# A change to a kernel

A Trainium2 kernel in raw Bass. Each change is traced through the code before it is run; then its result is given, and at the end why.

## The inputs

From the reference program:

~~~python
kernel_name = 'mk_decoder_preln_d1_seqx_r8_6e1b73'
~~~

The reference program's inputs, by name, type and shape:

~~~text
x: float32 [8, 128, 512]
ctx_4096: float32 [8, 128, 512]
itok_BxS2_0_2047: int32 [8, 128]
L0_attn_Wq_down: float32 [512, 64]
L0_attn_Wq_up: float32 [64, 512]
L0_attn_Wq_rope: float32 [512, 8192]
L0_attn_Wkv_down: float32 [512, 64]
L0_attn_Wk_up: float32 [64, 512]
L0_attn_Wv_up: float32 [64, 512]
L0_attn_Wk_rope: float32 [512, 64]
L0_attn_Wo: float32 [512, 512]
L0_xattn_Wq: float32 [512, 512]
L0_xattn_Wk: float32 [512, 128]
L0_xattn_Wv: float32 [512, 128]
L0_xattn_Wo: float32 [512, 512]
L0_ffn_gate_w: float32 [8, 512]
L0_ffn_base_w: float32 [512, 512]
L0_ffn_base_b: float32 [512]
L0_ffn_lora_A: float32 [8, 16, 512]
L0_ffn_lora_B: float32 [8, 512, 16]
~~~

## The kernel

This version passes the check below. Parts that the changes do not touch are left out, as marked.

~~~python
import math
from collections import namedtuple
from contextlib import ExitStack
import concourse.bass as bass
from concourse import mybir
F32 = mybir.dt.float32
F16 = mybir.dt.float16
I32 = mybir.dt.int32
ALU = mybir.AluOpType
ACT = mybir.ActivationFunctionType
AX = mybir.AxisListType
P = 128
B, S, DM = 8, 128, 512
TOK = B * S
KT = DM // P
HALF = TOK // 2
EPS = 1e-5
WS = 256.0
H, HD, RD, LAT = 128, 4, 64, 64
GH = 4
NG = H // GH
HT = H // KT
GW = GH * RD
CR = 3 * HD
CROW = RD
MROW = RD + GH * CR
MS = 16.0
PSC = 64.0
ATT_SCALE = float(HD + RD) ** -0.5
VC = HD + 1
XH, NKV, XD_, THETA = 32, 8, 16, 10000.0
REP = XH // NKV
HF = XD_ // 2
XT_H = P // XD_
XS = float(XD_) ** -0.5
XVC = XD_ + 1
KW = NKV * XD_
XROW = P // 2
X3 = 3 * XD_
UQ, UC = XT_H // 2, XT_H // 2 + XT_H // REP
NU = B * KT
TWO_PI = (6.28125, 0.0019340515136718750, 1.2556659146e-06)
MAGIC = 1.5 * 2 ** 23
E, R, SCALING = 8, 16, 2.0
# ... lines 45 to 51 stand in the diff
Job = namedtuple("Job", "g t n r p s k w")
def job(h):
    if h < LATE:
        g, t, k = h // 2, h % 2, h // 2 % 2
    else:
        g = G0 + h - LATE if h < TURN else NG - 1 - (h - TURN)
        t, k = h // TURN, (0, 2, 1, 3)[h % 4]
    return Job(g, t, h, h // 2, h // 2 % 2, h % 2, k, g % 2)
def ago(g, par, t, d):
    if isinstance(g, int):
        return job(2 * g + t - d) if 0 <= 2 * g + t - d < NH else None
    back = (d - t + 1) // 2
    r, p, t = (g - back if back else g), (par + back) % 2, (t - d) % 2
    return Job(r, t, 2 * r + t, r, p, t, p, p)
def later(n, first):
    return not isinstance(n, int) or n >= first
BY_DVE = range(LATE - 3, TURN - 4)
def pool_lows(n, b):
    return 4 * n + b + 1 - (sum((m, 3) <= (n, b) for m in BY_DVE) if isinstance(n, int) else 0)
def dve_lows(n):
    return sum(m <= n for m in BY_DVE)
def shares(h):
    return [(T, h - (16 * T + 26)) for T in range(KT - 1) if 0 <= h - (16 * T + 26) < B]
def build(nc, x, ctxT, pos, wdkr, wup, wqr, wo, xwq, xwkv, xwo, bw, ag, lb, bb, out):
    es = ExitStack()
    with es:
        def sem(name):
            return es.enter_context(nc.semaphore(name))
        top = [(nc.sbuf_base + 63) // 64 * 64]
        size = {F32: 4, F16: 2, I32: 4}
        def sb(name, shape, dt=F32):
            n = size[dt]
            for s in shape[1:]:
# ... lines 85 to 125 left out
        before = sb("before", [P, E, E])
# ... lines 127 to 132 left out
        W16 = sb("W16", [P, 2, 2, KT, GW], F16)
        Wh, Wl = W16[:, :, 0], W16[:, :, 1]
# ... lines 135 to 184 left out
        xvz = sb("xvz", [P, B, NKV, 32])
# ... lines 186 to 233 left out
        OD = nc.dram_tensor("head_outputs", [NG, GH * VC, GH, B, S], F32, kind="Internal").ap()
        WD = nc.dram_tensor("wqr_parts", [LG, P, 2, KT, GW], F16, kind="Internal").ap()
# ... lines 236 to 246 left out
        s_ws = sem("w_split")
        s_vg = sem("vg_ready")
        s_q, s_qh, s_ql = sem("q_ready"), sem("q_high"), sem("q_low")
# ... lines 250 to 261 left out
        s_wst, s_wr = sem("w_stored"), sem("w_back")
# ... lines 263 to 277 left out
        s_xvz, s_ow, s_bk = sem("xv_zeros"), sem("xo_copied"), sem("xo_turned")
# ... lines 279 to 291 left out
        FIRST, LAST = -2 * KT, (B + 3) * KT - 3
# ... lines 293 to 316 left out
        def looped(eng, half, first, last):
            with eng.Fori(0, (last - first + 1) // 2) as i:
                for g, par in ((2 * i + first, 1), (2 * i + first + 1, 0)):
                    for t in range(2):
                        half(g, par, t)
        def spelled(half, first, last):
            for g in range(first, last + 1):
                for t in range(2):
                    half(g, g % 2, t)
        def reached(g, first, behind=0):
            return not isinstance(g, int) or first <= g < NG + behind
        @block.sync
        def _(sp):
# ... lines 330 to 347 left out
            def contents(g, par):
                if not isinstance(g, int) or g >= 2:
                    sp.wait_ge(s_b, 8 * (g - 1))
                for j in range(GH):
                    r = CROW + CR * j
                    sp.dma_start(QC[r:r + CR, par, :, j, :], YD[bass.ds(g * GH + j, 1)].rearrange("h r k -> (h r) k")
                                 ).then_inc(s_y[par], 16)
                sp.dma_start(KC[CROW:MROW, par, :], XD[bass.ds(g * GH, GH)].rearrange("h r k -> (h r) k")
                             ).then_inc(s_y[par], 16)
            def late_contents(j):
                sp.wait_ge(s_b, 4 * (j.n - 3))
                sl = slice(j.t * HALF, (j.t + 1) * HALF)
                for i in range(GH):
                    r = CROW + CR * i
                    sp.dma_start(QC[r:r + CR, j.p, j.s, i, :], YD[j.g * GH + i, :, sl]).then_inc(s_yl[j.n % 4], 16)
                if j.k >= 2:
                    sp.wait_ge(s_kc, 4)
                sp.dma_start(kc(j.k)[CROW:MROW, sl], XD[j.g * GH:(j.g + 1) * GH, :, sl].rearrange("h r k -> (h r) k")
                             ).then_inc(s_yl[j.n % 4], 16)
            def q_again(j):
                sp.wait_ge(s_qh, 4 * j.n + 4)
                sp.dma_start(QS[RD:P, j.p, j.s], QC[0:RD, j.p, j.s]).then_inc(s_qd[j.s], 16)
            def maxima(j):
                sp.wait_ge(s_me, j.n + 1)
                sp.dma_start(QC[MROW:MROW + 1, j.p, j.s], mT[:, j.s, :]).then_inc(s_md[j.s], 16)
            def outputs(j):
                sp.wait_ge(s_oe, j.n + 1)
                for b in range(4):
                    sp.dma_start(OD[bass.ds(j.g, 1), :, :, 4 * j.t + b, :].rearrange("a r j q -> (a r) j q"),
                                 OS[32 * b:32 * b + GH * VC, j.s, :]).then_inc(s_od[j.s], 16)
            def w_in(g, par):
                sp.dma_start(Wraw[:, par], wqr[bass.ds(g, 1)].rearrange("a p k n -> (a p) k n")).then_inc(s_w[par], 16)
            def half(g, par, t):
                J = lambda d: ago(g, par, t, d)
                if J(2):
# ... lines 383 to 389 stand in the diff
                if J(4):
# ... lines 391 to 408 stand in the diff
                sl = slice(x0 * S, x1 * S)
                sums = src[:, VC * j + HD:VC * (j + 1), j, sl].to_broadcast([QG, HD, (x1 - x0) * S])
                sp.dma_start(U[rows, T, sl], src[:, VC * j:VC * j + HD, j, sl]).then_inc(done, 16)
                sp.dma_start(SU[rows, sl], sums).then_inc(done, 16)
            def quarter(T, j):
                for t in range(2):
                    sp.wait_ge(s_od[t], 64 * (T + 1) * QG)
                if T >= 1:
                    sp.wait_ge(s_un, B * T)
                gather(T, j, 0, B, s_ud[T])
            def half_quarter(t, j):
                for s in range(2):
                    sp.wait_ge(s_od[s], 64 * (NG if t else (TURN + 1 - s) // 2))
                sp.wait_ge(s_un, B * (KT - 2) + B // 2 * (t + 1))
                gather(KT - 1, j, t * B // 2, (t + 1) * B // 2, s_ue if t else s_ud[KT - 1])
            store(0)
            sp.wait_ge(s_yx[0], 16 * 6)
            sp.wait_ge(s_zero, 3)
            contents(0, 0)
            sp.wait_ge(s_ws, 1)
            sp.dma_start(Wraw[:, 0], wqr[2]).then_inc(s_w[0], 16)
            contents(1, 1)
            store(1)
            store(2)
            q_again(job(0))
            spelled(half, 1, 1)
            store(3)
            spelled(half, 2, 2)
            sp.wait_ge(s_yx[3], 16 * 6)
            sp.wait_ge(s_vl, B)
            for g, (t, d, done) in enumerate(((wo_sb, wo, s_wo), (wx_raw, xwq, s_wx), (xwo_sb, xwo, s_ffn), (bw_raw, bw, s_ffn))):
                spelled(half, 3 + g, 3 + g)
                sp.dma_start(t[:], d).then_inc(done, 16)
            for T in range(1, KT):
                sp.wait_ge(s_yx[T], 16 * 6)
            for T in range(KT - 1):
                looped(sp, half, 8 * T + (5 if T else 7), 8 * T + 8)
# ... lines 446 to 451 stand in the diff
            maxima(job(NH - 2))
# ... lines 453 to 462 stand in the diff
            outputs(job(NH - 1))
            for j in range(GH):
                half_quarter(1, j)
            def x_maxima(u):
                sp.wait_ge(s_xme, u + 1)
                for h in range(2):
                    row = XROW * h + X3
                    sp.dma_start(KQ[row:row + 1, u % 4, 0:UQ, :], xmT[REP * h:REP * (h + 1), u % 2, :]).then_inc(s_xmd[u % 2], 16)
            def result(b):
                sp.wait_ge(s_x3, b + 1)
                sp.dma_start(out[b], xs[:, b, :]).then_inc(s_out, 16)
            for u in range(NU):
                x_maxima(u)
                if u % KT == KT - 1 and u // KT >= 3:
                    result(u // KT - 3)
            for b in range(B - 3, B):
                result(b)
            sp.wait_ge(s_out, 16 * B)
        @block.gpsimd
        def _(pool):
            nc.gpsimd.memset(ident[:], 0.0).then_inc(s_pch, 1)
            pool.wait_ge(s_pch, 1)
            nc.gpsimd.affine_select(out=ident[:], in_=ident[:], compare_op=ALU.not_equal, fill=1.0,
                                    base=0, pattern=[[-1, P]], channel_multiplier=1).then_inc(s_id, 1)
            nc.gpsimd.memset(power[:], -0.5)
            nc.gpsimd.memset(xv[:, :, :, XD_], 1.0)
            nc.gpsimd.memset(wscale[:], WS)
            for i in range(HF):
                nc.gpsimd.memset(invf[:, i:i + 1], 1.0 / THETA ** (2 * i / XD_))
            nc.gpsimd.memset(before[:], 1.0).then_inc(s_con, 1)
            pool.wait_ge(s_con, 1)
            nc.gpsimd.affine_select(out=before[:], in_=before[:], compare_op=ALU.is_gt, fill=0.0, base=0,
                                    pattern=[[1, E], [-1, E]], channel_multiplier=0).then_inc(s_con, 1)
# ... lines 496 to 506 left out
            def high(g, par):
                if not isinstance(g, int) or g >= 2:
                    pool.wait_ge(s_q, 4 * (g - 1))
                pool.wait_ge(s_w[par], 8 * (g - par) + 16)
                nc.gpsimd.tensor_tensor(Wh[:, par], Wraw[:, par], wscale[:].to_broadcast([P, KT, GW]), ALU.mult).then_inc(s_pch, 1)
            def rest(g, par):
# ... lines 513 to 515 left out
                nc.gpsimd.tensor_tensor(Wl[:, par], Wraw[:, par], Wh[:, par], ALU.subtract).then_inc(s_ws, 1)
            def values(g, par):
                if not isinstance(g, int) or g >= 2:
# ... lines 519 to 528 left out
            def p_low(j):
                for b in range(3 if isinstance(j.n, int) and j.n in BY_DVE else 4):
                    pool.wait_ge(s_ph, 4 * j.n + b + 1)
                    nc.gpsimd.tensor_tensor(Pl[:, 4 * j.s + b], PR[:, b], Ph[:, 4 * j.s + b], ALU.subtract).then_inc(s_pl, 1)
            def late_rest(g):
                par, n = g % 2, g - G0
# ... lines 535 to 552 left out
            rest(1, 1)
            pool.wait_ge(s_kvl, 1)
            nc.gpsimd.memset(V[:, 0, :, :, HD], 1.0)
            nc.gpsimd.memset(V[:, 1, :, :, HD], 0.0).then_inc(s_zero, 1)
            pool.wait_ge(s_vl, B)
            pool.wait_ge(s_zero, 4)
            values(0, 0)
            pool.wait_ge(s_vg, 1)
            nc.gpsimd.memset(KC2[96:P], MS).then_inc(s_zero, 1)
            pool.wait_ge(s_zero, 5)
            for i in range(2):
                nc.gpsimd.tensor_copy(KC2[0:RD, i, :], KS[0:RD, :]).then_inc(s_kc, 1)
            pool.wait_ge(s_kc, 4)
            def half(g, par, t):
                J = lambda d: ago(g, par, t, d)
                if t == 0:
                    high(g + 1, 1 - par)
                if J(3):
                    if t == 0:
                        p_low(J(3))
                if t == 0:
                    rest(g + 1, 1 - par)
                    if reached(g, 2):
                        values(g - 1, 1 - par)
                if t == 1:
                    p_low(J(3))
            spelled(half, 1, 2)
            looped(pool, half, 3, G0 - 1)
            for h in range(LATE, NH):
                p_low(job(h - 3))
                if h < TURN - 1:
                    late_rest(job(h).g + 1)
                if h == LATE:
# ... lines 586 to 598 stand in the diff
            pool.wait_ge(s_q, 2 * NH)
            nc.gpsimd.memset(kst[:, :, :, :, X3], MS).then_inc(s_kx, 1)
            for n in range(NH - 3, NH):
                p_low(job(n))
            pool.wait_ge(s_kx, 2)
            def inverse(n, b):
                if 0 <= b < B:
                    pool.wait_ge(n_var[n], b + 1)
                    nc.gpsimd.tensor_tensor(rstd[:, n, b:b + 1], rstd[:, n, b:b + 1], power[:], ALU.pow).then_inc(n_sd[n], 1)
            for u in range(FIRST, LAST):
                b, r = (u + 1) // KT, (u + 1) % KT
                if r == 0 and 0 <= b - 2 < B:
                    v = b - 2
                    if v == 0:
                        pool.wait_ge(s_ffn, 80)
                    pool.wait_ge(n_xn[2], v + 1)
                    nc.gpsimd.tensor_tensor(xs[:, v, :], xs[:, v, :], bias[:], ALU.add).then_inc(s_xb, 1)
                if r == 1 and 0 <= b + 1 < B:
                    v = b + 1
                    pool.wait_ge(s_xqp, v + 1)
                    if v == 0:
                        pool.wait_ge(s_b, 4 * NH)
                    if v >= 2:
                        pool.wait_ge(s_xt, KT * (v - 1))
                    q, t = (w.rearrange("p (h d) -> p h d", d=XD_) for w in (qr[:], rt[:, 0]))
                    part = [qst[:, v % 2, :, XD_ * i:XD_ * (i + 1)] for i in range(3)]
                    t1 = rt[:, 1].rearrange("p (h d) -> p h d", d=XD_)
                    nc.gpsimd.tensor_tensor(part[0], t, t1, ALU.add).then_inc(s_qst, 1)
                    nc.gpsimd.tensor_tensor(part[1], t, t1, ALU.add)
                    pool.wait_ge(s_qst, v + 1)
                    pool.wait_ge(s_xqa, v + 1)
                    nc.gpsimd.tensor_tensor(part[2], q, part[0], ALU.subtract).then_inc(s_xqr, 1)
                if r == 2:
# ... lines 632 to 646 left out
        def _(act):
            act.wait_ge(s_wd, 16)
            nc.scalar.activation(wd_h[:], wd_raw[:], ACT.Copy, scale=WS).then_inc(s_wdh, 1)
            def q_high(j, c):
                if c == 0 and later(j.n, 4):
                    act.wait_ge(s_b, 4 * (j.n - 3))
                act.wait_ge(s_q, 2 * j.n + c + 1)
# ... lines 654 to 712 left out
            def exps(j, b):
                act.wait_ge(s_b, 4 * j.n + b + 1)
                if isinstance(j.n, int) and j.n - 1 in BY_DVE and b == 3:
                    act.wait_ge(s_dl, dve_lows(j.n - 1))
                elif later(j.n, 1):
# ... lines 718 to 725 left out
            def late_high(g):
                par = g % 2
                act.wait_ge(s_w[par], 16 * (g // 2 + 1))
                act.wait_ge(s_q, 2 * (LATE + g - 1 - G0))
                if g == NG - 1:
                    act.wait_ge(s_wst, 16)
                nc.scalar.activation(Wh[:, par], Wraw[:, par], ACT.Copy, scale=WS).then_inc(s_wa, 1)
            def half(g, par, t):
# ... lines 734 to 736 left out
                if isinstance(g, int) and LATE <= 2 * g + t < TURN - 1:
# ... lines 738 to 745 left out
            spelled(half, 1, 2)
            looped(act, half, 3, G0 - 1)
            spelled(half, G0, NG - 1)
# ... lines 749 to 754 left out
            act.wait_ge(s_q, 2 * NH)
# ... lines 756 to 789 left out
            for u in range(FIRST, LAST):
# ... lines 791 to 832 left out
        def _(dve):
# ... lines 834 to 855 left out
            def x_stats(half):
                batches = range(half * B // 2, (half + 1) * B // 2)
# ... lines 858 to 951 left out
            def half(g, par, t):
                J = lambda d: ago(g, par, t, d)
                h = 2 * g + t if isinstance(g, int) else None
# ... lines 955 to 957 left out
                    o_out(J(4))
                if h == 2:
                    max_out(job(0))
                if h is not None and 22 <= h < 26:
                    angles(h - 22)
                for b in range(4):
                    row_max(J(1), b)
                    if b == 1 and h is not None:
                        for piece in shares(h):
                            inverse_sums(*piece)
                    if b == 2 and h is not None and h - 3 in BY_DVE:
                        p_low(J(3))
                q_low(J(0), 0)
                if h is not None:
                    for piece in shares(h):
                        apply_sums(*piece)
                max_out(J(1))
            def inverse_sums(T, b):
                sl = slice(b * S, (b + 1) * S)
                dve.wait_ge(s_ud[T], 32 * GH)
                chain[0] += 1
                nc.vector.reciprocal(SU[:, sl], SU[:, sl]).then_inc(s_dch, 1)
            def apply_sums(T, b):
                sl = slice(b * S, (b + 1) * S)
                dve.wait_ge(s_dch, chain[0])
                nc.vector.tensor_tensor(U[:, T, sl], U[:, T, sl], SU[:, sl], ALU.mult).then_inc(s_un, 1)
            def normalise(T, b):
                sl = slice(b * S, (b + 1) * S)
                dve.wait_ge(*((s_ud[T], 32 * GH) if T < KT - 1 or b < B // 2 else (s_ue, 32 * GH)))
                link(nc.vector.reciprocal(SU[:, sl], SU[:, sl]))
                nc.vector.tensor_tensor(U[:, T, sl], U[:, T, sl], SU[:, sl], ALU.mult).then_inc(s_un, 1)
            spelled(half, 1, 2)
            looped(dve, half, 3, 10)
# ... lines 991 to 998 stand in the diff
                if half:
                    dve.wait_ge(s_kvr, 1)
                    dve.wait_ge(s_xqr, 2)
                krt = rt[:].rearrange("p a (b n) -> p a b n", b=B // 2)
                k = krc[:, nb].rearrange("p b h (a f) -> p b (h a) f", a=2)
                pair = krc[:, nb].rearrange("p b h (a f) -> p b h a f", a=2)
                t = krt[:, 0].rearrange("p b (h f) -> p b h f", f=HF)
                turned = krt[:, 1].rearrange("p b (h a f) -> p b h a f", a=2, f=HF)
                nc.vector.tensor_tensor(t, k, cosk[:, nb, None, :].to_broadcast([P, B // 2, 2 * NKV, HF]), ALU.mult)
                for a in range(2):
                    last = nc.vector.tensor_tensor(turned[:, :, :, a, :], pair[:, :, :, 1 - a, :],
                                                   sink[:, nb, a, None, :].to_broadcast([P, B // 2, NKV, HF]), ALU.mult)
                link(last)
                nc.vector.tensor_tensor(krc[:, nb].rearrange("p b h d -> p b (h d)"), krt[:, 0], krt[:, 1], ALU.add
                                        ).then_inc(s_kvr, 1)
            def split_low(n):
                l, w, h = ((Wxl, wx_raw, Wxh), (wol, xwo_sb, woh), (bwl, bw_raw, bwh), (agl, ag_raw, agh))[n]
                dve.wait_ge(s_xh, n + 1)
                nc.vector.scalar_tensor_tensor(l[:], w[:], WS, h[:], ALU.mult, ALU.subtract).then_inc(s_xl, 1)
            def rope_factors():
                dve.wait_ge(s_sc, 1)
                for co, si, f in ((cosq, sinq, XS / WS), (cosk, sink, 1.0)):
                    nc.vector.tensor_scalar(co[:], sincos[:, 1], f, None, ALU.mult)
                    nc.vector.tensor_scalar(si[:, :, 0, :], sincos[:, 0], -f, None, ALU.mult)
                    last = nc.vector.tensor_scalar(si[:, :, 1, :], sincos[:, 0], f, None, ALU.mult)
                link(last)
            def norm_stats(n, b):
                if 0 <= b < B:
                    if n == 1:
                        dve.wait_ge(s_x1, b + 1)
                    link(nc.vector.bn_stats(stats[:, n, :], xs[:, b, :]))
                    link(nc.vector.bn_aggr(mv[:, n, b, :], stats[:, n, :]))
                    nc.vector.tensor_scalar(rstd[:, n, b:b + 1], mv[:, n, b, 1:2], EPS, None, ALU.add).then_inc(n_var[n], 1)
# ... lines 1032 to 1050 left out
            def x_outputs(u):
# ... lines 1052 to 1059 left out
                for i in range(2):
                    last = nc.vector.tensor_tensor(to[:, :, i], o[:, i, :, :, 0:XD_],
                                                   by[:, :, i, :, None].to_broadcast([P, 2, 2, XD_]), ALU.mult)
                last.then_inc(s_xon, 1)
                dve.wait_ge(s_xon, u + 1)
            def gate_first(b):
                dve.wait_ge(s_ge, b + 1)
                lg = low[:, b % 2, E * R:AG]
                link(nc.vector.tensor_reduce(mx[:], lg, AX.X, ALU.max))
                nc.vector.tensor_scalar(ex[:], lg, mx[:], None, ALU.subtract).then_inc(s_gx, 1)
                one, other = lg[:, :, None].to_broadcast([P, E, E]), lg[:, None, :].to_broadcast([P, E, E])
                nc.vector.tensor_tensor(gt[:], other, one, ALU.is_gt)
                link(nc.vector.tensor_tensor(eq[:], other, one, ALU.is_equal))
                link(nc.vector.tensor_tensor(eq[:], eq[:], before[:], ALU.mult))
                link(nc.vector.tensor_tensor(gt[:], gt[:], eq[:], ALU.add))
                link(nc.vector.tensor_reduce(rank[:], gt[:], AX.X, ALU.add))
            def gate_last(b):
                dve.wait_ge(s_gy, b + 1)
                link(nc.vector.scalar_tensor_tensor(ex[:], rank[:], 1.5, ex[:], ALU.is_lt, ALU.mult))
                link(nc.vector.tensor_reduce(mx[:], ex[:], AX.X, ALU.add))
                link(nc.vector.reciprocal(mx[:], mx[:]))
                link(nc.vector.tensor_scalar(ex[:], ex[:], mx[:], SCALING, ALU.mult, ALU.mult))
                l = low[:, b % 2, 0:E * R].rearrange("p (e r) -> p e r", r=R)
                nc.vector.tensor_tensor(l, l, ex[:, :, None].to_broadcast([P, E, R]), ALU.mult).then_inc(s_lw, 1)
                dve.wait_ge(s_lw, b + 1)
            def x1(v):
                dve.wait_ge(s_o1, v + 1)
                nc.vector.tensor_tensor(xs[:, v, :], xs[:, v, :], PS[:, o1_bank(v), :], ALU.add).then_inc(s_x1, 1)
            o_out(job(NH - 4))
            q_low(job(NH - 1), 1)
            for b in range(4):
                row_max(job(NH - 1), b)
            normalise(KT - 2, 6)
            max_out(job(NH - 1))
            normalise(KT - 2, 7)
# ... lines 1095 to 1100 stand in the diff
            for u in range(FIRST, LAST):
                b, r = (u + 1) // KT, (u + 1) % KT
                if r == 1:
                    norm_low(2, b - 2, bF[0])
                    if 0 <= b - 3 < B:
                        v = b - 3
                        dve.wait_ge(s_f, v + 1)
                        dve.wait_ge(s_xb, v + 1)
                        nc.vector.scalar_tensor_tensor(xs[:, v, :], PS[:, base_bank(v), :], 1 / WS, xs[:, v, :],
                                                       ALU.mult, ALU.add).then_inc(s_x3, 1)
                if r == 2 and 0 <= b - 1 < B:
                    v = b - 1
                    dve.wait_ge(s_oT, v + 1)
                    nc.vector.tensor_tensor(O2l[:, v % 2], PS[:, bF[0], :].rearrange("p (k s) -> p k s", k=KT),
                                            O2h[:, v % 2], ALU.subtract).then_inc(s_oTl, 1)
                if r == 3:
                    norm_low(1, b + 2, bF[0])
                if 0 <= u + 2 < NU:
                    x_max(2 * u + 4)
                    x_max(2 * u + 5)
                if r == 3:
                    if 0 <= b - 1 < B:
                        v = b - 1
                        dve.wait_ge(s_o2, v + 1)
                        nc.vector.scalar_tensor_tensor(xs[:, v, :], PS[:, bF[1], :], 1 / WS, xs[:, v, :],
                                                       ALU.mult, ALU.add).then_inc(s_x2, 1)
                        dve.wait_ge(s_x2, v + 1)
                if 0 <= u - 1 < NU:
                    x_outputs(u - 1)
                if r == 0:
                    norm_rows(2, b - 2)
                    if 0 <= b + 1 < B:
                        v = b + 1
                        dve.wait_ge(s_xq, v + 1)
                        if v >= 1:
                            dve.wait_ge(s_xqr, v)
                        rope(PS[:, bF[0], :], rt, XH, v, cosq, sinq).then_inc(s_xqp, 1)
                        dve.wait_ge(s_xqp, v + 1)
                        if v == 0:
                            dve.wait_ge(s_b, 4 * NH)
                        nc.vector.tensor_tensor(qr[:], rt[:, 0], rt[:, 1], ALU.add).then_inc(s_xqa, 1)
                if r == 1:
                    norm_stats(1, b + 2)
                if r == 2:
                    norm_rows(1, b + 2)
                    if 0 <= b - 2 < B:
                        gate_first(b - 2)
                if r == 3:
                    if b - 1 == B - 1:
                        norm_stats(2, b - 1)
                    if 0 <= b - 2 < B:
# ... lines 1152 to 1159 stand in the diff
                if u == FIRST + 2:
                    normalise(KT - 1, 2)
                    o_out(job(NH - 1))
                if u == FIRST + 3:
                    normalise(KT - 1, 3)
                    x1(2)
                if u == FIRST + 4:
                    x1(3)
                if u == -1:
                    for v in range(B // 2, EARLY):
                        normalise(KT - 1, v)
                    for v in range(B // 2, EARLY):
                        x1(v)
                if u in (1, 2, 3):
                    split_low(u)
                if u in (1, 3):
                    normalise(KT - 1, 6 + u // 2)
                if u == 2:
                    k_rope(1)
                if u in O1_AT:
                    x1(O1_AT[u])
        @block.tensor
        def _(pe):
            mm = nc.tensor.matmul
            def parts(bank, xh, xl, wh, wl, c0, c1, start=True, stop=True):
                for k in range(KT):
                    for n, (xt, wt) in enumerate([(xh, wh), (xh, wl), (xl, wh)]):
                        last = mm(PS[:, bank, 0:c1 - c0], xt[:, k], wt[:, k, c0:c1],
                                  start=(start and k == 0 and n == 0), stop=(stop and k == KT - 1 and n == 2))
                return last
            pe.wait_ge(s_id, 1)
            for b in range(B):
                pe.wait_ge(n_xn[0], b + 1)
                if b >= 4:
                    pe.wait_ge(n_tl[0], b - 3)
                for k in range(KT):
                    last = nc.tensor.transpose(PS[:, bT[b % 4], k * S:(k + 1) * S], xn[:, b, k * P:(k + 1) * P], ident[:])
                last.then_inc(n_tp[0], 1)
            pe.wait_ge(s_wds, 1)
            down = [(wd_h, XTh), (wd_h, XTl), (wd_l, XTh)]
            for t in range(2):
                pe.wait_ge(n_tl[0], 4 * (t + 1))
                for k in range(KT):
                    for n, (wt, xt) in enumerate(down):
                        last = mm(PS[:, 2 + t, :], wt[:, k, 0:2 * LAT], xt[:, k, t * HALF:(t + 1) * HALF],
                                  start=(k == 0 and n == 0), stop=(k == KT - 1 and n == 2))
                last.then_inc(s_c, 1)
            def bank_read(kind, n):
                last, i = seated(kind, n)
                pe.wait_ge({"u": s_ul, "kv": s_kvo, "v": s_vl}[last], i + 1)
            def up_content(i):
                T, w, t, bank = up_item(i)
                if i < 4:
                    pe.wait_ge(s_cl, i + 1)
                else:
                    bank_read("u", i)
                for n, wt in enumerate((up_h, up_l)):
                    last = mm(PS[:, bank, :], wt[:, w, T * P:(T + 1) * P], CS[:, w, t * HALF:(t + 1) * HALF],
                              start=(n == 0), stop=(n == 1))
                last.then_inc(s_u, 1)
            products = sorted(((k, n) for k in range(KT) for n in range(3)), key=lambda x: x[1] == 2)
            def project(j, c, q):
                sl = slice(j.t * HALF, (j.t + 1) * HALF)
                split = isinstance(j.n, int) and LATE < j.n < TURN
# ... lines 1224 to 1231 stand in the diff
                        pe.wait_ge(s_ql, 4 * j.n + 2 * (c - 1))
                for i in range(3 * q, 3 * q + 3):
                    k, n = products[i]
                    if split and i == 2 * KT:
                        pe.wait_ge(s_wp, 2 * (j.g - G0) - 1 + c)
                    wt, xt = ((Wh, XTh), (Wh, XTl), (Wl, XTh))[n]
                    last = mm(PS[:, bQ[c], :], wt[:, j.w, k, c * P:(c + 1) * P], xt[:, k, sl],
                              start=(i == 0), stop=(i == 3 * KT - 1))
                if q == KT - 1:
                    last.then_inc(s_q, 1)
            pe.wait_ge(s_wds, 2)
            for i in range(4):
                up_content(i)
            for k in range(KT):
                for n, (wt, xt) in enumerate(down):
                    for t in range(2):
                        last = mm(PS[RD * t:RD * (t + 1), 2 + t, :], wt[:, k, 2 * LAT:], xt[:, k, t * HALF:(t + 1) * HALF],
                                  start=(k == 0 and n == 0), stop=(k == KT - 1 and n == 2))
                        if k == KT - 1 and n == 2:
                            last.then_inc(s_c, 1)
            for c in range(4):
                for k in range(KT):
                    project(job(c // 2), c % 2, k)
                up_content(4 + 2 * c)
                up_content(5 + 2 * c)
            pe.wait_ge(s_kvl, 1)
            pe.wait_ge(s_ctl, KT)
            def rough_scores(j, i):
                b = 4 * j.t + i
                if i == 0:
                    if not later(j.n, 1):
                        pe.wait_ge(s_kc, 2)
                        pe.wait_ge(s_cl, 6)
                    if isinstance(j.n, int) and j.n >= LATE:
                        pe.wait_ge(s_yl[j.n % 4], 80 * ((j.n - LATE) // 4 + 1))
                    elif j.t == 0:
# ... lines 1268 to 1302 left out
            def weigh(j):
                if isinstance(j.n, int) and j.n in BY_DVE:
                    pe.wait_ge(s_dl, dve_lows(j.n))
                pe.wait_ge(s_pl, pool_lows(j.n, 3))
                if isinstance(j.n, int) and j.n >= LATE:
                    pe.wait_ge(s_vg, LATE // 2 + j.n - LATE + 1)
                elif j.t == 0:
# ... lines 1310 to 1317 left out
            def half(g, par, t):
                J = lambda d: ago(g, par, t, d)
                for n in range(8):
                    project(J(0), n // KT, n % KT)
                    if n == 0 and isinstance(g, int) and 2 * g + t == 2:
# ... lines 1323 to 1328 left out
                        scores(J(2), n - 3)
                    if n == 7:
                        max_turn(J(1))
                        if J(3):
                            weigh(J(3))
            def output(v, T):
                pe.wait_ge(s_un, B * T + v + 1)
                last = mm(PS[:, o1_bank(v), :], U[:, T, v * S:(v + 1) * S], wo_sb[:, T, :], start=(T == 0), stop=(T == KT - 1))
                if T == KT - 1:
                    last.then_inc(s_o1, 1)
            spelled(half, 1, 2)
            looped(pe, half, 3, G0 - 1)
            spelled(half, G0, NG - 1)
            pe.wait_ge(s_wo, 16)
            for i in range(4):
                rough_scores(job(NH - 1), i)
                if i == 0:
                    pe.wait_ge(s_ql, 4 * NH - 2)
                if i < KT - 1:
                    output(0, i)
            pe.wait_ge(s_ql, 4 * NH)
            for i in range(4):
                scores(job(NH - 2), i)
                if i < KT - 1:
                    output(1, i)
                if i == 0:
                    max_turn(job(NH - 1))
            weigh(job(NH - 3))
            pe.wait_ge(s_m, 4 * NH)
            for T in range(KT - 1):
                output(2, T)
            for i in range(4):
                scores(job(NH - 1), i)
# ... lines 1362 to 1372 stand in the diff
            last_read = {}
            def take(bank, sem, value):
                if bank in last_read:
                    pe.wait_ge(*last_read[bank])
                last_read[bank] = (sem, value)
            def turn(u):
                b, t = u // KT, u % KT
                if u >= 1:
                    pe.wait_ge(s_kq, u)
                if u >= 2:
                    pe.wait_ge(s_xme, u - 1)
                if t == 0:
                    pe.wait_ge(s_xqr, b + 1)
                q = qst[:, b % 2].rearrange("p h r -> p (h r)")
                k = kst[:, b % 2].rearrange("p h a r -> p (h a r)")
                for c in range(UC):
                    src = q[:, (t * UQ + c) * P:(t * UQ + c + 1) * P] if c < UQ else \
                        k[:, (t * (UC - UQ) + c - UQ) * P:(t * (UC - UQ) + c - UQ + 1) * P]
                    last = nc.tensor.transpose(PT16[:, c * S:(c + 1) * S], src, id16)
                last.then_inc(s_xt, 1)
            def x_rough(u):
                pe.wait_ge(s_kq, u + 1)
                if u >= 1:
                    pe.wait_ge(s_xm, 2 * u)
                for j in range(REP):
                    for h in range(2):
                        r = XROW * h
                        last = mm(PS[:, 2 + h, j * S:(j + 1) * S], KQ[r:r + X3, u % 4, j], KQ[r:r + X3, u % 4, UQ + 2 * j // REP],
                                  start=True, stop=True)
                        if j == REP - 1:
                            last.then_inc(s_s, 1)
            def x_max_turn(u):
                pe.wait_ge(s_xm, 2 * u + 2)
# ... lines 1406 to 1420 left out
            def x_weigh(u):
# ... lines 1422 to 1425 left out
                pe.wait_ge(s_xvz, 2)
                for g in range(2):
                    for h in range(2):
                        r = 32 * (2 * g + h)
                        last = mm(PS[r:r + 32, 1, 0:2 * S], xvz[:, b, 2 * t + g, :], XPT[:, u % 2, h, 2 * g * S:2 * (g + 1) * S],
# ... lines 1431 to 1446 left out
            for u in range(FIRST, LAST):
# ... lines 1448 to 1468 left out
                if r == 1:
                    if 0 <= b - 3 < B:
                        v = b - 3
                        if v < B - 2:
                            take(bF[1], s_x3, v + 1)
                            base(v)
                        pe.wait_ge(s_lT, v + 1)
                        pe.wait_ge(s_ffn, 80)
                        mm(PS[:, base_bank(v), :], lowT[:, v % 2], lb_sb[:], start=False, stop=True).then_inc(s_f, 1)
                    norm_turn(2, b - 2, bF[0])
                if r == 2:
                    if 0 <= b - 2 < B:
                        v = b - 2
                        pe.wait_ge(n_tl[2], v + 1)
                        take(bF[1], s_ge, v + 1)
                        pe.wait_ge(s_xl, 4)
                        parts(bF[1], Ah2[:, v % 2], Al2[:, v % 2], agh, agl, 0, AG).then_inc(s_lg, 1)
                        if v == B - 1:
                            base(v)
                    if 0 <= b - 1 < B:
                        v = b - 1
                        pe.wait_ge(s_xon, KT * (v + 1))
                        take(bF[0], s_oTl, v + 1)
                        for k in range(KT):
                            last = nc.tensor.transpose(PS[:, bF[0], k * S:(k + 1) * S], O2[:, v % 2, k * P:(k + 1) * P], ident[:])
                        last.then_inc(s_ot, 1)
                if r == 3:
                    if 0 <= b - 1 < B:
                        v = b - 1
                        pe.wait_ge(s_oTl, v + 1)
                        take(bF[1], s_x2, v + 1)
                        pe.wait_ge(s_xl, 2)
                        parts(bF[1], O2h[:, v % 2], O2l[:, v % 2], woh, wol, 0, DM).then_inc(s_o2, 1)
# ... lines 1502 to 1510 stand in the diff
                if u in O1_AT:
                    v = O1_AT[u]
                    pe.wait_ge(s_oe, NH)
                    take(bF[1], s_x1, v + 1)
                    for T in range(KT):
                        output(v, T)
                if 0 <= u + 2 < NU:
                    x_rough(u + 2)
                if 0 <= u + 1 < NU:
                    x_max_turn(u + 1)
                if u == -1:
                    output(4, KT - 1)
                    output(5, KT - 1)
                if u == 0:
                    pe.wait_ge(s_x1, EARLY)
                if 0 <= u < NU:
                    x_scores(u)
                if 0 <= u - 1 < NU:
                    x_weigh(u - 1)
def kernel(**inputs):
    import numpy as np
    import concourse.bacc as bacc
    from concourse.bass_utils import run_bass_kernel_spmd
    a = {k: np.asarray(v) for k, v in inputs.items()}
    rows = lambda w: np.ascontiguousarray(w.reshape(KT, P, -1).transpose(1, 0, 2))
    arrays = {
        "x": a["x"],
        "ctxT": rows(a["ctx_4096"].reshape(TOK, DM).T),
        "pos": np.ascontiguousarray(a["itok_BxS2_0_2047"].T),
        "wdkr": rows(np.concatenate([a["L0_attn_Wq_down"], a["L0_attn_Wkv_down"], a["L0_attn_Wk_rope"]], 1)),
        "wup": np.ascontiguousarray(np.stack([np.concatenate([a[f"L0_attn_W{w}_up"]] * 2, 0) for w in "qkv"], 1)),
        "wqr": np.ascontiguousarray(a["L0_attn_Wq_rope"].reshape(KT, P, NG, GW).transpose(2, 1, 0, 3)),
        "wo": rows(a["L0_attn_Wo"].reshape(KT, NG // KT, GH, HD, DM).transpose(0, 2, 1, 3, 4).reshape(DM, DM)),
# ... lines 1544 to 1557 left out
~~~

## The check

Each version is built for the chip and then run in the instruction-level simulator with its race detector on. The run must end, and the outputs must be finite and agree with the reference within bounds. A version can fail by a data race, a semaphore race, a deadlock, NaN or inf, wrong values, a read of memory that it has not written, or a refusal by the build. The simulator fills memory that was never written with NaN and refuses most reads of bytes that still belong to an earlier tile.

## Change 1, to the kernel above

~~~diff
--- before.py
+++ after.py
@@ -45,7 +45,7 @@
 AG = E * R + E
 NH = 2 * NG
 QG = NG // KT
-LG = 3
+LG = 1
 G0 = NG - LG
 LATE = NH - 2 * LG
 TURN = LATE + LG
@@ -383,7 +383,7 @@
                     maxima(J(2))
                 if t == 0 and reached(g, 2):
                     contents(g, par)
-                if t == 1:
+                if t == 1 and reached(g, 1, -2):
                     sp.wait_ge(s_ws, g + 1)
                     w_in(g + 2, par)
                 q_again(J(1))
@@ -391,18 +391,10 @@
                     outputs(J(4))
             def late_half(h):
                 maxima(job(h - 2))
-                if h == NH - 2:
-                    sp.wait_ge(s_q, 2 * h)
-                    sp.wait_ge(s_wst, 16)
-                    sp.dma_start(W16[:, G0 % 2], WD[0]).then_inc(s_wr, 16)
                 q_again(job(h - 1))
                 if h + 1 < NH:
                     late_contents(job(h + 1))
                 outputs(job(h - 4))
-                if h == LATE:
-                    sp.wait_ge(s_ws, G0 + 1)
-                    w_in(NG - 1, G0 % 2)
-                    sp.dma_start(WD[0], W16[:, G0 % 2]).then_inc(s_wst, 16)
             def gather(T, j, x0, x1, done):
                 src = OD[T * QG:(T + 1) * QG].rearrange("g r j b q -> g r j (b q)")
                 rows = slice(j * P // GH, (j + 1) * P // GH)
@@ -446,6 +438,7 @@
                 for j in range(GH):
                     spelled(half, 8 * T + 9 + j, 8 * T + 9 + j)
                     quarter(T, j)
+            spelled(half, 29, G0 - 1)
             late_contents(job(LATE))
             for h in range(LATE, NH):
                 late_half(h)
@@ -453,10 +446,10 @@
             outputs(job(NH - 4))
             q_again(job(NH - 1))
             maxima(job(NH - 1))
+            outputs(job(NH - 3))
+            outputs(job(NH - 2))
             for j in range(GH):
                 half_quarter(0, j)
-            outputs(job(NH - 3))
-            outputs(job(NH - 2))
             sp.wait_ge(s_b, 4 * NH)
             sp.dma_start(lb_sb[:], lb).then_inc(s_ffn, 16)
             sp.dma_start(bias[:], bb.to_broadcast([P, DM])).then_inc(s_ffn, 16)
@@ -586,13 +579,13 @@
                     values(G0 - 1, (G0 - 1) % 2)
                 else:
                     late_values(job(h - 1))
+                if h == LATE:
+                    nc.gpsimd.memset(xvz[:], 0.0).then_inc(s_xvz, 1)
                 if h == TURN:
-                    nc.gpsimd.memset(xvz[:], 0.0).then_inc(s_xvz, 1)
-                if h == TURN + 1:
                     pool.wait_ge(s_kvo, B)
                     pool.wait_ge(s_xvz, 1)
                     nc.gpsimd.tensor_copy(xvz[:, :, :, 0:XVC], xv[:]).then_inc(s_xvz, 1)
-                if h == TURN + 2:
+                if h == TURN:
                     pool.wait_ge(s_red, 1)
                     nc.gpsimd.tensor_copy(id16, ident[:]).then_inc(s_kx, 1)
             late_values(job(NH - 1))
@@ -991,8 +984,8 @@
             spelled(half, 11, 16)
             looped(dve, half, 17, 20)
             spelled(half, 21, 24)
-            looped(dve, half, 25, G0 - 1)
-            spelled(half, G0, NG - 1)
+            looped(dve, half, 25, 28)
+            spelled(half, 29, NG - 1)
             def k_rope(half):
                 b0 = half * B // 2
                 nb = slice(b0, b0 + B // 2)
@@ -1095,6 +1088,7 @@
             split_low(0)
             o_out(job(NH - 3))
             o_out(job(NH - 2))
+            rope_factors()
             normalise(KT - 1, 0)
             normalise(KT - 1, 1)
             x1(0)
@@ -1152,8 +1146,6 @@
                         gate_last(b - 2)
                     if b - 1 < B - 1:
                         norm_stats(2, b - 1)
-                if u == FIRST:
-                    rope_factors()
                 if u == FIRST + 1:
                     x1(1)
                     k_rope(0)
@@ -1224,8 +1216,6 @@
                 if q == 0:
                     if c == 0 and split:
                         pe.wait_ge(s_wa, j.g - G0)
-                    elif c == 0 and isinstance(j.n, int) and j.n == NH - 1:
-                        pe.wait_ge(s_wr, 16)
                     elif c == 0 and not (isinstance(j.n, int) and j.n >= TURN):
                         pe.wait_ge(s_ws, j.g + 1)
                     if later(j.n, 1):
@@ -1362,11 +1352,13 @@
                 if i < KT - 1:
                     output(3, i)
             weigh(job(NH - 2))
-            output(0, KT - 1)
             pe.wait_ge(s_e, 4 * NH)
             for T in range(KT - 1):
                 output(4, T)
             weigh(job(NH - 1))
+            for T in range(KT - 1):
+                output(5, T)
+            output(0, KT - 1)
             output(1, KT - 1)
             def base(v):
                 parts(base_bank(v), Ah2[:, v % 2], Al2[:, v % 2], bwh, bwl, 0, DM, stop=False)
@@ -1502,9 +1494,6 @@
                     if b - 2 == B - 2:
                         base(B - 2)
                     norm_turn(1, b + 2, bF[0])
-                if u == FIRST + 2:
-                    for T in range(KT - 1):
-                        output(5, T)
                 if u == FIRST + 3:
                     output(2, KT - 1)
                     output(3, KT - 1)
~~~

### Trace

1. Hunks in order.
 - Constants: `LG` 3 to 1. With `NG`=32 and `NH`=64, `G0` goes 29 to 31, `LATE` 58 to 62, `TURN` 61 to 63, and `WD` shrinks to one part.
 - SP `half`: `w_in` is guarded by `reached(g, 1, -2)` (`Wraw`, `s_w`, `s_ws`).
 - SP `late_half`: the `WD` store and reload are removed (`s_wst`, `s_wr`, `W16`).
 - SP: `spelled(half, 29, G0 - 1)` is added.
 - SP tail: `outputs` of jobs 61 and 62 move ahead of `half_quarter(0, j)` (`OD`, `s_od`, `U`, `SU`).
 - Pool: the `xvz` memset, `xvz` copy and `id16` copy get new trip conditions.
 - DVE: loop ranges become 25..28 and 29..31.
 - DVE: `rope_factors()` moves before `normalise(KT - 1, 0)` (`s_sc`, `cosq`, `sinq`, `cosk`, `sink`).
 - PE `project`: the `s_wr` wait is dropped.
 - PE: `output(0, KT - 1)` and `output(5, T)` move to after `weigh(job(NH - 1))` (banks `o1_bank(0)`, `o1_bank(5)`).

2. Jobs. For h=61: g=30, t=1, k=0. For h=62: g=31+62-62=31, t=62//63=0, p=1, s=0, k=(0,2,1,3)[2]=1, w=1. For h=63: g=31-(0)=31, t=1, p=1, s=1, k=3, w=1. Every (g, t) occurs once. `BY_DVE` = range(59, 59) is empty, so `pool_lows(n, b)` = 4n+b+1 and `dve_lows` is never awaited. `p_low` on Pool then makes 4 increments for each job, which matches.

3. Who makes the weights of group 31? Pool runs `looped(pool, half, 3, G0 - 1)`: (30-3+1)//2=14 trips, the last taking g=29 and 30, so `high` and `rest` reach 31. `late_rest` needs h<62 and never runs. ACT's guard `LATE <= 2 * g + t < TURN - 1` is 62<=h<62, so its late branch is empty too. Both halves of that split therefore come from Pool.

4. `Wraw` supply. `w_in(g + 2)` runs for g=1..29, in loops and in spelled groups, giving groups 3..31. With groups 0, 1 and 2 loaded before, each parity gets 16 loads, or 256. `high(31)` waits `8 * 30 + 16` = 256 on `s_w[1]`, the full sum. `w_in(31)` waits `s_ws` >= 30, which is `rest(29)`, the last reader of that slot. At g=30 the guard is 30<30, so no load of group 32 past the end of `wqr` is issued.

5. `W16` reuse. `high(31)` waits `s_q` >= 4*30=120, the two products of each of halves 0..59, so group 29 in parity 1 has been read. PE at n=62: `split` is 62<62, false; n>=`TURN` is false; it waits `s_ws` >= 32, met by `rest(31)`. At n=63 it does not wait, but it reads the same parity 1 weights, already awaited by the same in-order queue. The removed `s_wr` wait protected a `WD` reload that no longer exists.

6. Contents. SP covers 21..24 in the loop, 25..28 spelled with quarters, then 29 and 30. `contents(30, 0)` waits `s_b` >= 232, halves 0..57, so group 28 is done. `late_contents(job(62))` waits 236, halves 0..58; it writes `QC[.., 1, 0]` and only the first token half of `kc(1)`. Half 59 may still read `kc(1)`; does that collide? Half 59 has t=1 and takes the second half, so no. Job 63 waits 240 and writes `QC[.., 1, 1]` and `kc(3)`, after `s_kc` >= 4. Each issues five DMAs, 80, on `s_yl[2]` and `s_yl[3]`; PE waits `80 * ((j.n - LATE) // 4 + 1)` = 80. One DMA group per semaphore gives no partial-count ambiguity of the kind the Trainium skill's DMA page warns of.

7. V values. `values` runs for 0..29 up to the loop's end and for 30 at h=62: 31 increments of `s_vg`, by its place in the count. `late_values(62)` makes 32, `late_values(63)` 33. `weigh` awaits 31+n-61: 32 and 33. The body of `late_values` is left out; its job arguments now have t equal to s, and the printed counts agree.

8. Outputs and gather. SP now issues `outputs` of 58 and 59 in `late_half`, then 60, 61, 62. `half_quarter(0, j)` waits `s_od[0]` >= 64*32 and `s_od[1]` >= 64*31. Slot 0 holds jobs 0,2,..62, that is 32 outputs, all of t=0; slot 1 has 1..61, 31 outputs. Without the move the first wait would need job 62 before its issue. With it, both are full counts with nothing further in flight. The second half waits 64*32 on both after `outputs(job(63))`.

9. Does waiting for `s_oe` >= 63 on SP close a cycle? `outputs(62)` needs `o_out(62)`, thus `weigh(62)`, thus scores of 63, thus `maxima(63)`. SP issues `maxima(job(NH - 1))` before `outputs(61)`. DVE does `max_out(63)` before `o_out(61)` and `o_out(62)`, and both of these precede `normalise(KT - 1, 0)`, which waits for the gather. No cycle.

10. Sums. `shares` gives T=2, b=0..5 at h=58..63. Those need integer groups: DVE spells 29..31, so all six pieces run. Symbolic `looped(dve, half, 25, 28)` takes h=50..57, which have no shares, and has an even group count. After `normalise(KT - 2, 6)` and 7, `s_un` is 24. `s_ud[2]` is supplied by `quarter(2, 3)` after SP half 28, whose last output is job 53, available before h=58. The T=3 gather of `SU` waits `s_un` >= 20, so the first four T=2 batches have been used.

11. Pool copies. `xvz` memset moves from h=61 to 62, its copy from 62 to 63 with `s_xvz` >= 1 and `s_kvo` >= B kept; `id16` stays at h=63 since `TURN + 2` was 63. None becomes earlier, and the consumer's `s_xvz` >= 2 still has two increments.

12. PE tail. `output(5, T)` awaits `s_un` up to 22, reached at h=63. Is its bank free? It now follows `pe.wait_ge(s_e, 4 * NH)`, while `weigh(63)` result may still be unread. The definition of `o1_bank` is left out. The old place had no printed wait on `s_oe` either, and DVE's `o_out(63)` sits in the same unit FIRST+2; late outputs taking `bF[1]` do wait `s_oe` >= NH. x_scores(0) waits `s_x1` >= `EARLY`, which suggests that outputs 4 and 5 sit in score banks, and these are released by `s_e` 256. Nothing printed shows a conflict.

13. `output(0, 3)` awaits `s_un` >= 25 and now follows `weigh(63)`. `weigh(63)` needs Pool and ACT for job 63 and `o_out(62)`, none behind DVE's `x1(0)`. `s_o1` still rises for v=0,1,2,3,4,5, so `x1(v)` reads the right sum.

14. `rope_factors` now runs before `normalise(3, 0)`, `x1(0)` and `norm_stats(1, 0)`. Could ACT's `s_sc` depend on any of these? The ACT lines are left out. The angles come at h=22..25, and nothing printed ties them to `x1(0)`. Could the tables overwrite live bytes? `o_out(62)` already proves `weigh(62)` complete, which is the PE point that old `x1(0)` gave. `link(last)` still orders the later `k_rope(0)`.

15. The counts close for the new split point: weights, contents, values, outputs and sums all match. The riskiest accesses are `output(5, T)` in its earlier place, closed as far as printed by `pe.wait_ge(s_e, 4 * NH)`, and the earlier `rope_factors()`, guarded by `dve.wait_ge(s_sc, 1)`. No fault is established, so the forecast is a pass, with the unseen ACT and bank lines as the remaining risk.

Verdict before the run: it passes the check (chance of passing: 84 in 100).

### Result

The version passed the check.

## Why change 1 passed

A near version deadlocked:

~~~text
DeadlockException: Deadlock detected!
simulate(): machine quiescent with 40 timeline(s) still parked — deadlock:
  core 0 I-1385: parked on SemWait { wait: SyncWait { sync_type: semaphore, id: 152, ant_name: Some("o_out"), wait_mode: sem_ge_imm, wait_value: Some(64), wait_reg: None }, receive_overhead_ns: 0 }
  core 0 I-1837: parked on SemWait { wait: SyncWait { sync_type: semaphore, id: 196, ant_name: Some("var_ready1"), wait_mode: sem_ge_imm, wait_value: Some(1), wait_reg: None }, receive_overhead_ns: 35 }
[cut]
~~~

From that version to this one:

~~~diff
--- before.py
+++ after.py
@@ -985,6 +985,6 @@
             looped(dve, half, 17, 20)
             spelled(half, 21, 24)
-            looped(dve, half, 25, G0 - 1)
-            spelled(half, G0, NG - 1)
+            looped(dve, half, 25, 28)
+            spelled(half, 29, NG - 1)
             def k_rope(half):
                 b0 = half * B // 2
~~~

The easiest place to break is the split of the DVE halves. `shares(h)` runs only where `h` is an integer, and `looped` passes a symbolic `g`, so `h` is `None`. With T=2, `h - (16 * T + 26)` is h-58, so halves 58 to 63 must be spelled to do batches 0 to 5. `LG = 1` makes `G0` 31. The version keeps `looped(dve, half, 25, 28)` and `spelled(half, 29, NG - 1)`, so all six run. `normalise(KT - 2, 6)` and `normalise(KT - 2, 7)` then bring `s_un` to 24, and `normalise(KT - 1, 0)` to the 25 that `output(0, KT - 1)` awaits.

The near version looped 25 to 30 and lost batches 0 to 3. `s_un` stood at 16+2+2=20, just enough for `half_quarter(0, j)`. Two `normalise` calls made it 22. PE then waited for 25 in `output(0, KT - 1)`, while DVE waited in `x1(0)` for the `s_o1` that this output gives. DVE never reached `o_out(job(NH - 1))` or `norm_stats(1, 0)`. That fits the parked waits on `o_out` at 64 (I-1385) and `var_ready1` at 1 (I-1837). The PE and DVE pair is likely, since the message is cut. The deciding rule comes from the code. Before the change, `G0` was 29 and the original split gave the same ranges.

The trace in hindsight. The forecast was right. Step 10 decided it: it ties the pieces to integer groups, spells 29..31 and counts `s_un` to 24. Step 13 adds the 25 that `output(0, KT - 1)` needs. Steps 7, 12, 13 and 14 leaned on left-out lines: `late_values`, `o1_bank`, the waits of `weigh` and `o_out`, and ACT's side of `s_sc`. Step 12's placing of outputs 4 and 5 in score banks was a guess. The pass settles, for the simulator, the open doubts about the bank of `output(5, T)` and the early `rope_factors()`. Nothing was run on a chip.

To carry over. When a constant moves the boundary between symbolic loops and spelled-out trips, list the trips whose work is guarded by an integer index, and recount the semaphore that this work increments up to its next wait.
